# A change to a kernel

A Trainium2 kernel in raw Bass. Each change is traced through the code before it is run; then its result is given, and at the end why.

## The inputs

From the reference program:

~~~python
kernel_name = 'mk_gnn_preln_d2_gnn_r64_4d4f76'
~~~

The reference program's inputs, by name, type and shape:

~~~text
x: float32 [100000, 256]
src: int32 [25000]
dst: int32 [25000]
edge_weight: float32 [25000]
L0_gnn_W1: float32 [256, 256]
L0_gnn_b1: float32 [256]
L0_gnn_W2: float32 [256, 256]
L0_gnn_b2: float32 [256]
L0_gnn_W3: float32 [256, 256]
L0_gnn_b3: float32 [256]
~~~

## The kernel

This version passes the check below. Parts that the changes do not touch are left out, as marked.

~~~python
import concourse.bass as bass
from concourse import mybir
from contextlib import ExitStack
F32 = mybir.dt.float32
F16 = mybir.dt.float16
BF16 = mybir.dt.bfloat16
I32 = mybir.dt.int32
ALU = mybir.AluOpType
ACT = mybir.ActivationFunctionType
P = 128
N = 100000
D = 256
DC = D // P
E = 25000
EPS = 1e-5
ROWS = 512
DENSE = (N + ROWS - 1) // ROWS
NP_ = DENSE * ROWS
HI = NP_ // P
HC = (HI + P - 1) // P
HALF = HI // 2
PER = P - 1
TILES = 200
STEPS = TILES // 2
HT = (E + P - 1) // P
R = D + 2
SLOTS = 4
BIG = float(1 << 20)
MAGIC = 1.5 * (1 << 23)
assert STEPS % SLOTS == 0 and TILES * PER >= E and 2 * STEPS > DENSE and DENSE % SLOTS == 0
def gnn(nc, x, idx_ends, prev_ends, col_ends, row_ends, dst_nat, src_nat, weight_nat, W1, b1, W2, b2, W3, b3, out):
    ctx = ExitStack()
    with ctx:
        def sb(name, shape, dt=F32):
            return ctx.enter_context(nc.sbuf_tensor(name, shape, dt))
        def sem(name):
            return ctx.enter_context(nc.semaphore(name))
        def sems(name, n):
            return [sem(f"{name}{i}") for i in range(n)]
        node_table = nc.dram_tensor("node_table", (NP_, 2), F32).ap()
        plain = nc.dram_tensor("plain", (TILES * P, R), F32).ap()
        own_x = nc.dram_tensor("own_x", (TILES * P, D), F32).ap()
        cells = nc.dram_tensor("cells", (D * D, 1), F32).ap()
        key_rows = nc.dram_tensor("key_rows", (HT, P), F32).ap()
        V = [None] + [nc.dram_tensor(f"v{k}", (TILES * P, R), F32).ap() for k in (1, 2)]
        ident = sb("ident", [P, P])
        scanmat = sb("scanmat", [P, 2 * P + 1])
        ones = sb("ones", [P, P])
        iota = sb("iota", [P, HALF], F16)
        W = [sb(f"W{k}", [P, DC, D]) for k in (1, 2, 3)]
        WT = [sb(f"WT{k}", [P, DC, D]) for k in (1, 2)]
        W23 = sb("W23", [P, DC, D])
        W123 = sb("W123", [P, DC, D])
        bcol = sb("bcol", [P, 2, DC])
        beta = sb("beta", [1, 3, D])
        beta3 = sb("beta3", [P, D])
        bsum = sb("bsum", [1, 4, D])
        bparts = sb("bparts", [1, 3, D], BF16)
# ... lines 59 to 97 left out
        both = sb("both", [P, 8, 2])
# ... lines 99 to 114 left out
        S = sb("S", [P, 2, 2, P])
        own = sb("own", [P, SLOTS, 2, R])
        t1 = sb("t1", [P, 2, 2, R])
        vout = sb("vout", [P, SLOTS, 2, R])
        al = sb("al", [P, 2, 2, 4])
        tT = sb("tT", [P, 2 * DC * P])
        aT = sb("aT", [P, 2 * P])
        scat = sb("scat", [P, SLOTS, 4], I32)
        bank = [ctx.enter_context(nc.psum_tensor(f"bank{i}", [P, 512], F32)) for i in range(8)]
        tp, mm, pse = bank[0:2], bank[2:4], bank[4:8]
        s_idx = sem("s_idx")
        s_w = sem("s_w")
# ... lines 127 to 141 left out
        tg_ld = sems("tg_ld", SLOTS)
        v_ld = sems("v_ld", SLOTS)
        xd_ld = sems("xd_ld", SLOTS)
        out_sc = sems("out_sc", SLOTS)
        s_set = sem("s_set")
        s_pre = sem("s_pre")
        oh_ready = sem("oh_ready")
        oh_used = sem("oh_used")
        s_wt = sem("s_wt")
        s_banks = sem("s_banks")
        s_beta = sem("s_beta")
        s_hist = sem("s_hist")
        s_tot = sem("s_tot")
        s_tab = sem("s_tab")
        s_rep = sem("s_rep")
        scat_ready = sem("scat_ready")
        sidx_ready = sem("sidx_ready")
        pool_turn = sem("pool_turn")
        stats_done = sem("stats_done")
        sums_done = sem("sums_done")
        squares_done = sem("squares_done")
        var_ready = sem("var_ready")
        sqrt_ready = sem("sqrt_ready")
        recip_done = sem("recip_done")
        recip2_done = sem("recip2_done")
        recip3_done = sem("recip3_done")
        diff_done = sem("diff_done")
        scaled_done = sem("scaled_done")
        rs_ready = sem("rs_ready")
        nb_ready = sem("nb_ready")
        scale_ready = sem("scale_ready")
        norm_done = sem("norm_done")
        xn_ready = sem("xn_ready")
        tp_ready = sem("tp_ready")
        hT_ready = sem("hT_ready")
        mm_ready = sem("mm_ready")
        mm_used = sem("mm_used")
        S_ready = sem("S_ready")
        carry_ready = sem("carry_ready")
        ps_ready = sem("ps_ready")
        row_copied = sem("row_copied")
        ps_used = sem("ps_used")
        inv_ready = sem("inv_ready")
        t1_ready = sem("t1_ready")
        vout_ready = sem("vout_ready")
        al_ready = sem("al_ready")
        ttp_ready = sem("ttp_ready")
        tT_ready = sem("tT_ready")
        fin_mm = sem("fin_mm")
        fin_part = sem("fin_part")
        fin_ready = sem("fin_ready")
        s_inside = sem("s_inside")
        keys_st = sem("keys_st")
        weights_ld = sem("weights_ld")
        zero_ready = sem("zero_ready")
        zero_st = sem("zero_st")
        key_ld = sem("key_ld")
        same_ready = sem("same_ready")
        later_ready = sem("later_ready")
        cell_ready = sem("cell_ready")
        cell_copied = sem("cell_copied")
        cell_st = sem("cell_st")
        wm_ld = sem("wm_ld")
        l_x = sem("l_x")
        l_stats = sem("l_stats")
        l_sums = sem("l_sums")
        l_squares = sem("l_squares")
        l_var = sem("l_var")
        l_sqrt = sem("l_sqrt")
        l_rs = sems("l_rs", 4)
        l_nb = sem("l_nb")
        l_xn = sem("l_xn")
        l_tp = sem("l_tp")
        l_hT = sem("l_hT")
        l_mm = sem("l_mm")
        l_add = sem("l_add")
        l_st = sem("l_st")
        block = ctx.enter_context(nc.Block())
        def edge_pass(s):
            return s // STEPS + 1 if 0 <= s < 3 * STEPS else 0
        def is_dense(s):
            return 0 <= s < DENSE
        def kinds(s):
            return {"edge": [edge_pass(s - l) for l in range(5)], "dense": [is_dense(s - l) for l in range(5)],
                    "first": [edge_pass(s - l) > 0 and (s - l) % STEPS == 0 for l in range(5)],
                    "begins": s // SLOTS % GS if s // SLOTS % GS < 2 else 2}
        def walk(eng, step):
            groups, g = (3 * STEPS + SLOTS) // SLOTS, 0
            while g < groups:
                same = [kinds(SLOTS * g + p) for p in range(SLOTS)]
                e = g + 1
                while e < groups and [kinds(SLOTS * e + p) for p in range(SLOTS)] == same:
                    e += 1
                if e - g == 1:
                    for p in range(SLOTS):
                        step(SLOTS * g + p, g, p, same[p])
                else:
                    with eng.Fori(g, e) as i:
                        for p in range(SLOTS):
                            step(SLOTS * i + p, i, p, same[p])
                g = e
        def back(i, p, lag):
            return (i if p >= lag else i - 1), (p - lag) % SLOTS
        def wait_past(eng, semaphore, value):
            if not isinstance(value, int) or value > 0:
                eng.wait_ge(semaphore, value)
        GS = STEPS // SLOTS
        def in_pass(s, k):
            return s - (k - 1) * STEPS
        @block.sync
        def _(sp):
# ... lines 253 to 268 left out
            def wait(semaphore, value):
                sp.wait_ge(semaphore, value)
                sp.sem_inc(sp_turn, 1)
            def load_front(s, p, kd):
                row, slot_free = ROWS * s, 2 * s + 2
                k = kd["edge"][0]
                if k:
                    s1, edge_row = s + 1, 2 * P * in_pass(s, k)
                if kd["dense"][0]:
                    wait(mm_used, slot_free)
# ... lines 279 to 284 left out
            def load_plain(s, p, k):
                slot_free, rows = 2 * s + 2, bass.ds(2 * P * in_pass(s, k), 2 * P)
                wait(ps_ready, slot_free)
                wait(plain_st[p], 16 * GS)
                sp.dma_start(msg[:, p, :, :], plain[rows, :].rearrange("(u p) r -> p u r", p=P))\
                    .then_inc(plain_ld[p], 16)
            def load_own(s, i, p, k):
                s1, rows = s + 1, bass.ds(2 * P * in_pass(s, k), 2 * P)
                stored = 16 * (i - (k - 1) * GS + 1)
                vout_read = s - 3 if k == 2 else 2 * STEPS - 4 + p + 1
                wait(v_st[k - 1][p], stored)
                wait(t1_ready, s1)
                wait(vout_ready, vout_read)
                sp.dma_start(own[:, p, :, :], V[k - 1][rows, :].rearrange("(u p) r -> p u r", p=P))\
                    .then_inc(own_ld[p], 16)
            def load_own_x(s, p):
                free, rows = in_pass(s, 3) + 1, bass.ds(2 * P * in_pass(s, 3), 2 * P)
                wait(ox_st[p], 16 * GS)
                wait(fin_ready, free)
                sp.dma_start(xe[:, p, 2:4, :], own_x[rows, :].rearrange("(u p) r -> p u r", p=P))\
                    .then_inc(xd_ld[p], 16)
            def store(s, p, k, dense):
                row, passed = ROWS * s, 2 * s + 8 + 2
                if k in (1, 2):
                    edge_row, updated = 2 * P * in_pass(s, k), s + 1
                    rows = bass.ds(edge_row, 2 * P)
                    if k == 1:
# ... lines 312 to 321 left out
            def step(s, i, p, kd):
                k, k4 = kd["edge"][0], kd["edge"][4]
                load_front(s, p, kd)
                if k > 1 and k4 > 1:
                    load_plain(s, p, k)
                store(s - 4, p, k4, kd["dense"][4])
                if k > 1 and k4 <= 1:
                    load_plain(s, p, k)
                if k > 1:
                    load_own(s, i, p, k)
                if kd["edge"][2] == 3:
                    load_own_x(s - 2, back(i, p, 2)[1])
# ... lines 334 to 339 left out
            with sp.If(n_inside > 0):
                sp.dma_start(weights[:, :], weight_nat).then_inc(weights_ld, 16)
                sp.dma_start(key_rows.rearrange("t p -> p t"), key[:, :], allow_slow_non_contiguous=True)\
                    .then_inc(keys_st, 16)
                sp.wait_ge(zero_ready, 1)
# ... lines 345 to 361 left out
        def _(pool):
            pool.memset(ident[:, :], 0.0).then_inc(s_mem, 1)
            pool.memset(scanmat[:, 0:P], 1.0).then_inc(s_mem, 1)
            pool.memset(scanmat[:, P:2 * P], 0.0).then_inc(s_mem, 1)
# ... lines 366 to 368 left out
            pool.memset(bias_rhs[:, :], 0.0).then_inc(s_mem, 1)
            pool.memset(beta3[:, :], 0.0).then_inc(s_mem, 1)
            pool.memset(aT[:, :], 0.0).then_inc(s_mem, 1)
            pool.memset(hist[:, HI:HC * P], 0.0).then_inc(s_mem, 1)
            pool.memset(msg[:, :, :, D:R], 1.0).then_inc(s_mem, 1)
            pool.memset(hd[:, :, :, D:R], 1.0).then_inc(s_mem, 1)
            pool.memset(vout[:, :, :, D:R], 0.0).then_inc(s_mem, 1)
            pool.iota(iota[:, :], [[1, HALF]], base=0, channel_multiplier=0,
                      allow_small_or_imprecise_dtypes=True).then_inc(s_mem, 1)
            pool.wait_ge(s_mem, 14)
            for m in (ident[:, :], scanmat[:, P:2 * P]):
                pool.affine_select(out=m, in_=m, compare_op=ALU.not_equal, fill=1.0, base=0,
                                   pattern=[[-1, P]], channel_multiplier=1).then_inc(s_const, 1)
# ... lines 382 to 388 left out
            def gather(to, table, index, ready, bound=None):
                pool.indirect_dma_start(out=to, out_offset=None, in_=table,
                                        in_offset=bass.IndirectOffsetOnAxis(ap=index, axis=0),
                                        bounds_check=bound, oob_is_err=False).then_inc(ready, 16)
            def step(s, i, p, kd):
                k = kd["edge"][0]
                if k:
                    col = pool.snap(in_pass(s, k)) if not isinstance(s, int) else in_pass(s, k)
                    if k == 1:
                        wait_past(pool, xe_ld[p], 64 * i)
# ... lines 399 to 430 left out
                if kd["edge"][4] == 3:
# ... lines 432 to 439 left out
                    pool.wait_ge(scat_ready, t + 1)
                    pool.wait_ge(fin_ready, t + 1 + 4)
                    turn()
                    for u in range(2):
                        pool.indirect_dma_start(out=out, out_offset=bass.IndirectOffsetOnAxis(ap=scat[:, p, 2 + u:3 + u], axis=0),
                                                in_=osb[:, p, u, :], in_offset=None, bounds_check=node_bound,
                                                oob_is_err=False).then_inc(out_sc[p], 16)
            def turn():
                pool.sem_inc(pool_turn, 1)
# ... lines 449 to 453 left out
            with pool.If(n_inside > 0):
# ... lines 455 to 459 left out
                with pool.Fori(0, HT) as t:
# ... lines 461 to 464 left out
                    pool.indirect_dma_start(out=cells, out_offset=bass.IndirectOffsetOnAxis(ap=cell_col[:, 0:1], axis=0),
                                            in_=weight_col[:, 0:1], in_offset=None, bounds_check=cell_bound,
                                            oob_is_err=False).then_inc(cell_st, 16)
                    pool.wait_ge(cell_st, 16 * t + 16)
                    turn()
        @block.vector
        def _(dve):
            v = nc.vector
            count = [0]
            def link(ins):
                count[0] += 1
                ins.then_inc(s_set, 1)
                dve.wait_ge(s_set, count[0])
            dve.sem_inc(mm_used, 8)
            dve.sem_inc(S_ready, 4)
            dve.sem_inc(t1_ready, 4)
            dve.sem_inc(fin_ready, 4)
            dve.wait_ge(s_dnat, 16)
            v.tensor_scalar(hilo[:, 0, :], dnat[:, :], 8, None, ALU.logical_shift_right)
# ... lines 484 to 486 left out
            def onehots(i, j, c):
                dve.wait_ge(oh_used, 4 * i + j + 1)
                v.tensor_scalar(ohi[:, j, :], iota[:, 0:HALF], hilof[:, 0, bass.ds(c, 1)], None, ALU.is_equal)
                v.tensor_scalar(olo[:, j, :], iota[:, 0:2 * P], hilof[:, 1, bass.ds(c, 1)], None, ALU.is_equal)\
                    .then_inc(oh_ready, 1)
# ... lines 492 to 545 left out
            def named(ins, done, s):
                ins.then_inc(done, 1)
                dve.wait_ge(done, s + 1)
            def add(s, p, k):
                dve.wait_ge(mm_ready, 2 * s + k + 1)
                v.tensor_tensor(osb[:, p, 2 * k:2 * k + 2, :], mm[k][:, :].rearrange("p (j d) -> p j d", j=2),
                                xin[:, p, 2 * k:2 * k + 2, :], ALU.add).then_inc(mm_used, 1)
            def step(s, i, p, kd):
                q = p % 2
                (i1, p1), (i2, p2), (i3, p3) = (back(i, p, lag) for lag in (1, 2, 3))
                k, k2 = kd["edge"][0], kd["edge"][2]
                dense = kd["dense"][0]
                n = 8 if k == 1 else 4 if dense else 0
                hi = 12 if k2 == 1 else 10 if k == 1 else 4 if dense else 0
                if n:
                    dve.wait_ge(x_ld[p], 16 * (i + 1))
# ... lines 562 to 579 left out
                if k == 1:
                    v.tensor_copy(idx_slots[:, bass.ds(in_pass(s, 1), 1), 0:2].rearrange("p a k -> p (a k)"),
                                  tg[:, p, :, 1])
                if k2 == 1:
                    dve.wait_ge(carry_ready, 2 * (s - 2) + 2)
                    v.tensor_scalar(vv[:, 10:11], pse[2 * q][:, D + 1:D + 2], 1.0, None, ALU.add)
                    dve.wait_ge(ps_ready, 2 * (s - 2) + 8 + 2)
                    ins = v.tensor_scalar(vv[:, 11:12], pse[2 * q + 1][:, D + 1:D + 2], 1.0, None, ALU.add)
                if n:
                    dve.wait_ge(squares_done, s + 1)
                    dve.wait_ge(scaled_done, s + 1)
                    ins = v.scalar_tensor_tensor(vv[:, 0:n], square[:, 0:n], 0.25, scaled[:, 0:n], ALU.mult, ALU.add)
                if hi:
                    ins.then_inc(var_ready, 1)
                if kd["dense"][2]:
                    wait_past(dve, o_st[p2], 16 * i2)
                    add(s - 2, p2, 0)
                if hi:
                    dve.wait_ge(sqrt_ready, s + 1)
                    v.reciprocal(y[:, 0:hi], sq[:, q, 0:hi]).then_inc(recip_done, 1)
                if k:
                    dve.wait_ge(drow_ld[p], 16 * (i + 1))
                    dve.wait_ge(ps_ready, 2 * s + 6)
                    v.tensor_tensor(S[:, q, :, :], drow[:, p, :].rearrange("p (u e) -> p u e", u=2),
                                    col_sb[:, bass.ds(2 * in_pass(s, k), 2)].rearrange("p (u a) -> p u a", a=1)
                                    .broadcast_to([P, 2, P]), ALU.is_equal).then_inc(S_ready, 1)
                if hi:
                    dve.wait_ge(recip_done, s + 1)
                    v.scalar_tensor_tensor(yy[:, 0:hi], y[:, 0:hi], -0.5, y[:, 0:hi], ALU.mult, ALU.mult)\
                        .then_inc(recip2_done, 1)
                if hi:
                    dve.wait_ge(recip2_done, s + 1)
                    named(v.tensor_tensor(yyv[:, 0:hi], yy[:, 0:hi], vv[:, 0:hi], ALU.mult), recip3_done, s)
                    named(v.scalar_tensor_tensor(rs[:, q, 0:hi], yyv[:, 0:hi], 1.5, y[:, 0:hi], ALU.add, ALU.mult),
                          rs_ready, s)
                if k == 1:
                    v.tensor_tensor(rs[:, q, 4:6], rs[:, q, 4:6], rs[:, q, 8:10], ALU.mult).then_inc(scale_ready, 1)
                    if k2 == 1:
                        keep(s - 2, q)
                    dve.wait_ge(scale_ready, s + 1)
                elif k2 == 1:
                    keep(s - 2, q)
                if n:
                    v.scalar_tensor_tensor(nb[:, q, 0:n], both[:, 0:n, 0], -0.5, rs[:, q, 0:n], ALU.mult, ALU.mult)\
                        .then_inc(nb_ready, 1)
                if k2:
                    update(s - 2, i2, p2, q, k2, kd)
                if k2 == 3:
                    dve.wait_ge(ttp_ready, in_pass(s - 2, 3) + 1)
                    wait_past(dve, fin_mm, in_pass(s - 2, 3))
                    v.tensor_copy(aT[0:3, :], tp[1][0:3, 0:2 * P]).then_inc(al_ready, 1)
                if kd["edge"][3] == 3:
                    dve.wait_ge(xd_ld[p3], 16 * (i3 - 2 * GS + 1))
                    wait_past(dve, out_sc[p3], 32 * (i3 - 2 * GS))
                    dve.wait_ge(o_st[p3], 16 * (DENSE // SLOTS))
                    dve.wait_ge(fin_mm, in_pass(s - 3, 3) + 1)
                    for u in range(2):
                        last = v.scalar_tensor_tensor(
                            osb[:, p3, u, :], mm[p3 % 2][:, u * D:(u + 1) * D],
                            dinv_all[:, bass.ds(2 * in_pass(s - 3, 3) + u, 1)], xe[:, p3, 2 + u, :], ALU.mult, ALU.add)
                    last.then_inc(fin_ready, 1)
                if kd["dense"][2]:
                    add(s - 2, p2, 1)
            def keep(s, q):
                cols = bass.ds(2 * s, 2)
                v.tensor_copy(dinv_all[:, cols], rs[:, q, 10:12])
                v.tensor_copy(deg_all[:, cols], vv[:, 10:12])
            def update(s, i, p, q, k, kd):
                cols = bass.ds(2 * in_pass(s, k), 2)
                if k < 3:
                    wait_past(dve, vout_ready, s - 1)
                else:
                    dve.wait_ge(vout_ready, 2 * STEPS)
                    wait_past(dve, ttp_ready, in_pass(s, 3) - 1)
                if k == 1:
                    v.tensor_tensor(inv[:, q, :], rs[:, q, 10:12], rs[:, q, 10:12], ALU.mult)
                else:
                    if k == 2:
                        v.tensor_tensor(inv[:, q, :], dinv_all[:, cols], dinv_all[:, cols], ALU.mult)
                    dve.wait_ge(own_ld[p], 16 * (i - GS + 1))
                    if k == 3:
                        v.tensor_tensor(al[:, q, :, 0:2], own[:, p, :, D:R],
                                        deg_all[:, cols].rearrange("p (u a) -> p u a", a=1).broadcast_to([P, 2, 2]),
                                        ALU.mult)
                        v.tensor_tensor(al[:, q, :, 2], dinv_all[:, cols], deg_all[:, cols], ALU.mult)
                for u in range(2):
                    if u == 1 and (kd["first"][1] or not kd["edge"][1]):
                        dve.wait_ge(ps_ready, 2 * s + 8 + 2)
                    else:
                        dve.wait_ge(carry_ready, 2 * s + 2 + u)
                    ps = pse[2 * q + u][:, 0:D + 1]
                    if k == 1:
                        last = v.scalar_tensor_tensor(t1[:, q, u, 0:D + 1], hd[:, p, u, 0:D + 1],
                                                      rs[:, q, 10 + u:11 + u], ps, ALU.mult, ALU.add)
                    else:
                        last = v.tensor_tensor(t1[:, q, u, 0:D + 1], ps, own[:, p, u, 0:D + 1], ALU.add)
                last.then_inc(t1_ready, 1)
            walk(dve, step)
            dve.wait_ge(s_inside, 1)
            n_inside = dve.value_load(inside[0:1, 0:1], min_val=0, max_val=E)
            with dve.If(n_inside > 0):
                for p in range(SLOTS):
                    dve.wait_ge(out_sc[p], 32 * GS)
                v.memset(osb[:, 0, 0:2, :], 0.0).then_inc(zero_ready, 1)
                with dve.Fori(0, HT) as t:
                    dve.wait_ge(key_ld, 16 * t + 16)
                    v.scalar_tensor_tensor(same_key[:, :], key_row[:, :], key[:, bass.ds(t, 1)], scanmat[:, 0:P],
                                           ALU.is_equal, ALU.mult).then_inc(same_ready, 1)
                    dve.wait_ge(same_ready, t + 1)
                    v.tensor_reduce(later[:, :], same_key[:, :], mybir.AxisListType.X, ALU.max).then_inc(later_ready, 1)
                    dve.wait_ge(later_ready, t + 1)
                    v.scalar_tensor_tensor(cell[:, bass.ds(t, 1)], later[:, :], BIG, key[:, bass.ds(t, 1)],
                                           ALU.mult, ALU.add).then_inc(cell_ready, 1)
                dve.wait_ge(zero_st, 16)
                with dve.Fori(0, DENSE) as t:
                    dve.wait_ge(l_x, 16 * t + 16)
                    for j in range(4):
                        last = v.bn_stats(st[:, j, :], xin[:, 0, j, :])
                    named(last, l_stats, t)
# ... lines 699 to 703 left out
                        .then_inc(l_var, 1)
                    dve.wait_ge(l_sqrt, t + 1)
                    named(v.reciprocal(y[:, 0:4], sq[:, 0, 0:4]), l_rs[0], t)
                    named(v.scalar_tensor_tensor(yy[:, 0:4], y[:, 0:4], -0.5, y[:, 0:4], ALU.mult, ALU.mult), l_rs[1], t)
                    named(v.tensor_tensor(yyv[:, 0:4], yy[:, 0:4], vv[:, 0:4], ALU.mult), l_rs[2], t)
                    named(v.scalar_tensor_tensor(rs[:, 0, 0:4], yyv[:, 0:4], 1.5, y[:, 0:4], ALU.add, ALU.mult), l_rs[3], t)
                    v.scalar_tensor_tensor(nb[:, 0, 0:4], both[:, 0:4, 0], -0.5, rs[:, 0, 0:4], ALU.mult, ALU.mult)\
                        .then_inc(l_nb, 1)
                    dve.wait_ge(l_mm, t + 1)
                    for k in range(2):
                        last = v.tensor_tensor(osb[:, 0, 2 * k:2 * k + 2, :], mm[k][:, :].rearrange("p (j d) -> p j d", j=2),
                                               xin[:, 0, 2 * k:2 * k + 2, :], ALU.add)
                    last.then_inc(l_add, 1)
        @block.scalar
        def _(act):
            a = nc.scalar
            act.sem_inc(norm_done, 4)
            act.wait_ge(s_pre, 1)
            a.activation(WT[1][:, :, :].rearrange("p c n -> p (c n)"), bank[0][:, :], ACT.Copy)
            a.activation(WT[0][:, :, :].rearrange("p c n -> p (c n)"), bank[1][:, :], ACT.Copy).then_inc(s_wt, 1)
            act.wait_ge(s_pre, 4)
            a.activation(W23[:, :, :].rearrange("p c n -> p (c n)"), bank[2][:, :], ACT.Copy).then_inc(s_wt, 1)
            act.wait_ge(s_pre, 5)
            a.activation(W123[:, :, :].rearrange("p c n -> p (c n)"), bank[3][:, :], ACT.Copy)
            a.activation(beta[0:1, 0:2, :].rearrange("p c n -> p (c n)"), bank[4][0:1, 0:2 * D], ACT.Copy).then_inc(s_wt, 1)
            act.wait_ge(s_beta, 1)
            for k in range(3):
                act.dma_start(beta3[k:k + 1, :], beta[0:1, k, :]).then_inc(s_rows, 16)
                for j in range(2):
                    act.dma_start(bias_rhs[k:k + 1, j * D:(j + 1) * D], bparts[0:1, k, :]).then_inc(s_rows, 16)
            def copy_row(frm, to):
                a.activation(to, frm, ACT.Copy).then_inc(carry_ready, 1)
            def update(s, i, p, q, k):
                if k == 1:
                    wait_past(act, v_st[1][p], 16 * i)
                else:
                    act.wait_ge(v_st[1][p], 16 * GS)
                    wait_past(act, v_st[2][p], 16 * (i - GS))
                act.wait_ge(t1_ready, s + 1 + 4)
                if k == 2:
                    a.activation(vout[:, p, :, D + 1:R], own[:, p, :, D:D + 1], ACT.Copy)
                for u in range(2):
                    last = a.activation(vout[:, p, u, 0:D + 1], t1[:, q, u, 0:D + 1], ACT.Copy,
                                        scale=inv[:, q, u:u + 1])
                last.then_inc(vout_ready, 1)
            def evac(s, k):
                act.wait_ge(tp_ready, 2 * s + k + 1 + 4)
                wait_past(act, mm_ready, 2 * s + k - 1)
                a.activation(hT[:, k, :], tp[k][:, :], ACT.Relu).then_inc(hT_ready, 1)
            def step(s, i, p, kd):
                q = p % 2
                (i1, p1), (i2, p2) = back(i, p, 1), back(i, p, 2)
                k, k1, k2 = kd["edge"][0:3]
                hi = 12 if k2 == 1 else 10 if k == 1 else 4 if kd["dense"][0] else 0
                if hi:
                    act.wait_ge(var_ready, s + 1)
                    a.activation(sq[:, q, 0:hi], vv[:, 0:hi], ACT.Sqrt).then_inc(sqrt_ready, 1)
                if k == 1:
                    act.dma_start(own_x[bass.ds(2 * P * s, 2 * P), :].rearrange("(u p) r -> p u r", p=P),
                                  xe[:, p, 2:4, :]).then_inc(ox_st[p], 16)
                if kd["first"][1]:
                    wait_past(act, carry_ready, 2 * (s - 1))
                    act.sem_inc(carry_ready, 1)
                    if k2:
                        update(s - 2, i2, p2, q, k2)
                if k1 and not kd["first"][1]:
                    if k1 > 1:
                        act.wait_ge(v_ld[p1], 32 * (i1 - GS + 1))
                    else:
                        act.wait_ge(norm_done, s + 4)
                    act.wait_ge(ps_ready, 2 * (s - 2) + 8 + 2)
                    copy_row(pse[2 * q + 1][0:1, 0:R], msg[0:1, p1, 0, :])
                if kd["dense"][1]:
                    evac(s - 1, 0)
                if k1:
                    if kd["first"][1] and k1 > 1:
                        act.wait_ge(v_ld[p1], 32 * (i1 - GS + 1))
                    if kd["first"][1] and k1 == 1:
                        act.wait_ge(norm_done, s + 4)
                    act.wait_ge(ps_ready, 2 * (s - 1) + 8 + 1)
                    copy_row(pse[2 * (p1 % 2)][0:1, 0:R], msg[0:1, p1, 1, :])
                if k2 == 3:
                    act.wait_ge(ttp_ready, in_pass(s - 2, 3) + 1)
                    wait_past(act, fin_mm, in_pass(s - 2, 3))
                    a.activation(tT[:, :], tp[0][:, :], ACT.Copy).then_inc(tT_ready, 1)
                if kd["dense"][1]:
                    evac(s - 1, 1)
                if kd["dense"][0]:
                    act.wait_ge(tp_ready, 2 * s + 2)
                    act.wait_ge(nb_ready, s + 1)
                    for j in range(4):
                        last = a.activation(xn[:, q, j, :], xin[:, p, j, :], ACT.Relu, scale=rs[:, q, j:j + 1],
                                            bias=nb[:, q, j:j + 1])
                    last.then_inc(xn_ready, 1)
                if k == 1:
                    wait_past(act, plain_st[p], 16 * i)
                    act.wait_ge(t1_ready, s + 1)
                    act.wait_ge(nb_ready, s + 1)
                    for j in range(4):
                        to = msg[:, p, j, 0:D] if j < 2 else hd[:, p, j - 2, 0:D]
                        a.activation(to, xe[:, p, j, :], ACT.Relu, scale=rs[:, q, 4 + j:5 + j], bias=nb[:, q, 4 + j:5 + j])
                    a.activation(msg[:, p, :, D], rs[:, q, 8:10], ACT.Copy).then_inc(norm_done, 1)
                if k2 in (1, 2) and not kd["first"][1]:
                    update(s - 2, i2, p2, q, k2)
            walk(act, step)
            act.wait_ge(s_inside, 1)
            n_inside = act.value_load(inside[0:1, 0:1], min_val=0, max_val=E)
            with act.If(n_inside > 0):
                with act.Fori(0, DENSE) as t:
                    act.wait_ge(l_var, t + 1)
                    a.activation(sq[:, 0, 0:4], vv[:, 0:4], ACT.Sqrt).then_inc(l_sqrt, 1)
                    act.wait_ge(l_nb, t + 1)
                    for j in range(4):
                        last = a.activation(xn[:, 0, j, :], xin[:, 0, j, :], ACT.Relu, scale=rs[:, 0, j:j + 1],
                                            bias=nb[:, 0, j:j + 1])
                    last.then_inc(l_xn, 1)
                    act.wait_ge(l_tp, t + 1)
                    for k in range(2):
                        last = a.activation(hT[:, k, :], tp[k][:, :], ACT.Copy)
                    last.then_inc(l_hT, 1)
        @block.tensor
        def _(pe):
            t = nc.tensor
            pe.sem_inc(ps_ready, 8)
            pe.sem_inc(tp_ready, 4)
            pe.sem_inc(oh_used, 4)
            pe.wait_ge(s_const, 3)
            pe.wait_ge(s_w, 6 * 16)
            for w, b in ((W[1], 0), (W[0], 1)):
                for kc in range(DC):
                    for mc in range(DC):
                        o = (kc * DC + mc) * P
                        last = t.transpose(bank[b][:, o:o + P], w[:, mc, kc * P:(kc + 1) * P], ident[:, :])
            last.then_inc(s_pre, 1)
            def product(b, lhsT, rhs, wide):
                for mc in range(DC):
                    for kc in range(DC):
                        last = t.matmul(bank[b][:, mc * D:(mc + 1) * D], lhsT[:, kc, mc * P:(mc + 1) * P], rhs[:, kc, :],
                                        start=kc == 0, stop=kc == DC - 1)
                return last
            def histogram(i, j, start, stop):
                pe.wait_ge(oh_ready, 4 * i + j + 1)
                t.matmul(bank[5][:, 0:HALF], olo[:, j, 0:P], ohi[:, j, :], start=start, stop=stop)
                t.matmul(bank[6][:, 0:HALF], olo[:, j, P:2 * P], ohi[:, j, :], start=start, stop=stop)\
                    .then_inc(oh_used, 1)
            for j in range(SLOTS):
                histogram(0, j, j == 0, False)
            with pe.Fori(1, HT // SLOTS - 1) as i:
                for j in range(SLOTS):
                    histogram(i, j, False, False)
            for j in range(SLOTS):
                histogram(HT // SLOTS - 1, j, False, j == SLOTS - 1)
            pe.wait_ge(s_hist, 1)
            pe.wait_ge(s_wt, 1)
            for c in range(HC):
                last = t.matmul(bank[c][:, 0:2 * P + 1], hist[:, c * P:(c + 1) * P], scanmat[:, :], start=True, stop=True)
            last.then_inc(s_pre, 1)
            pe.wait_ge(s_tot, 1)
            t.matmul(bank[7][:, 0:HC], scanmat[:, 0:P], rowtot[:, :], start=True, stop=True)
            t.matmul(bank[7][:, 8:8 + HC], ones[:, :], rowtot[:, :], start=True, stop=True)
            t.matmul(bank[7][:, 16:17], ones[:, :], few[:, :], start=True, stop=True).then_inc(s_pre, 1)
            pe.wait_ge(s_banks, 1)
            product(2, WT[1], W[2], D).then_inc(s_pre, 1)
# ... lines 867 to 871 left out
                                    start=kc == 0, stop=kc == DC - 1)
            last.then_inc(s_pre, 1)
            pe.wait_ge(s_wt, 3)
            pe.wait_ge(s_tab, 1)
            pe.wait_ge(s_rows, 9 * 16)
            def transposes(s, q, k):
                pe.wait_ge(xn_ready, s + 1)
                wait_past(pe, hT_ready, 2 * s + k - 1)
                for j in range(2):
                    for c in range(DC):
                        o = (j * DC + c) * P
                        last = t.transpose(tp[k][:, o:o + P], xn[:, q, 2 * k + j, c * P:(c + 1) * P], ident[:, :])
                last.then_inc(tp_ready, 1)
            def dense(s, k):
                pe.wait_ge(hT_ready, 2 * s + k + 1)
                pe.wait_ge(mm_used, 2 * s + 7 + k)
                t.matmul(mm[k][:, :], ones_b[:, :], bias_rhs[:, :], start=True, stop=False)
                for j in range(2):
                    for c in range(DC):
                        o = (j * DC + c) * P
                        last = t.matmul(mm[k][:, j * D:(j + 1) * D], hT[:, k, o:o + P], W123[:, c, :],
                                        start=False, stop=j == 1 and c == DC - 1)
                last.then_inc(mm_ready, 1)
            def sums(s, i, p, k, first, u):
                q = p % 2
                pe.wait_ge(S_ready, s + 4 + 1)
                if first and u == 0:
                    if k == 1:
                        pe.wait_ge(norm_done, s + 4 + 1)
                    else:
                        pe.wait_ge(v_ld[p], 32 * (i - GS + 1))
                pe.wait_ge(carry_ready, 2 * s + 1 + u)
                pe.wait_ge(t1_ready, s + 3)
                t.matmul(pse[2 * q + u][:, 0:R], S[:, q, u, :], msg[:, p, u, :], start=True, stop=True)\
                    .then_inc(ps_ready, 1)
            def step(s, i, p, kd):
                q = p % 2
                i1, p1 = back(i, p, 1)
                k1, k2 = kd["edge"][1], kd["edge"][2]
                if kd["dense"][1]:
                    transposes(s - 1, p1 % 2, 0)
                if kd["dense"][2]:
                    dense(s - 2, 1)
                if k2 == 3:
                    pe.wait_ge(t1_ready, s - 2 + 4 + 1)
                    wait_past(pe, tT_ready, in_pass(s - 2, 3))
                    wait_past(pe, al_ready, in_pass(s - 2, 3))
                    for u in range(2):
                        t.transpose(tp[1][0:3, u * P:(u + 1) * P], al[:, q, u, 0:3], ident[:, :])
                        for c in range(DC):
                            o = (u * DC + c) * P
                            last = t.transpose(tp[0][:, o:o + P], t1[:, q, u, c * P:(c + 1) * P], ident[:, :])
                    last.then_inc(ttp_ready, 1)
                if k1:
                    sums(s - 1, i1, p1, k1, kd["first"][1], 0)
                if kd["dense"][1]:
                    transposes(s - 1, p1 % 2, 1)
                    dense(s - 1, 0)
                if k1:
                    sums(s - 1, i1, p1, k1, kd["first"][1], 1)
                if k2 == 3:
                    pe.wait_ge(tT_ready, in_pass(s - 2, 3) + 1)
                    pe.wait_ge(al_ready, in_pass(s - 2, 3) + 1)
                    pe.wait_ge(fin_ready, in_pass(s - 4, 3) + 1 + 4)
                    for u in range(2):
                        for c in range(DC):
                            o = (u * DC + c) * P
                            t.matmul(mm[q][:, u * D:(u + 1) * D], tT[:, o:o + P], W123[:, c, :], start=c == 0, stop=False)
                        last = t.matmul(mm[q][:, u * D:(u + 1) * D], aT[:, u * P:(u + 1) * P], beta3[:, :],
                                        start=False, stop=True)
                    last.then_inc(fin_mm, 1)
            walk(pe, step)
            pe.wait_ge(s_inside, 1)
            n_inside = pe.value_load(inside[0:1, 0:1], min_val=0, max_val=E)
            with pe.If(n_inside > 0):
                pe.wait_ge(wm_ld, 16)
                with pe.Fori(0, DENSE) as n:
                    pe.wait_ge(l_xn, n + 1)
                    for k in range(2):
                        for j in range(2):
                            for c in range(DC):
                                o = (j * DC + c) * P
                                last = t.transpose(tp[k][:, o:o + P], xn[:, 0, 2 * k + j, c * P:(c + 1) * P], ident[:, :])
                    last.then_inc(l_tp, 1)
                    pe.wait_ge(l_hT, n + 1)
                    for k in range(2):
                        for j in range(2):
                            for c in range(DC):
                                o = (j * DC + c) * P
                                last = t.matmul(mm[k][:, j * D:(j + 1) * D], hT[:, k, o:o + P], Wm[:, c, :],
                                                start=c == 0, stop=c == DC - 1)
                    last.then_inc(l_mm, 1)
def kernel(**inputs):
    import numpy as np
    import concourse.bacc as bacc
    from concourse.bass_utils import run_bass_kernel_spmd
    x = np.asarray(inputs["x"])
    src, dst, weight = (np.asarray(inputs[n]) for n in ("src", "dst", "edge_weight"))
    xp = np.zeros((NP_, D), x.dtype)
    xp[:N] = x
    d = np.full(TILES * PER + 2, N, np.int32)
    d[0], d[1:E + 1], d[-1] = -1, dst, N + 2
    sr = np.full(TILES * PER + 2, N + 1, np.int32)
    sr[1:E + 1] = src
    tile = np.arange(TILES)[::-1, None] * PER + 1
    lane = np.arange(1, P)[None, :] - 1
    def tiles(first, others):
        return np.concatenate([first, others], axis=1)
    own = tiles(d[tile], d[tile + lane])
    prev = tiles(d[tile], d[tile + lane - 1])
    col = tiles(d[tile + PER], d[tile + lane])
    srcs = tiles(np.full((TILES, 1), N + 1, np.int32), sr[tile + lane])
    def by_tiles(a, fill):
        return np.ascontiguousarray(np.concatenate([a, np.full(HT * P - E, fill, a.dtype)]).reshape(HT, P).T)
    def steps(a):
        return a.reshape(STEPS, 2, P).transpose(2, 0, 1)
    arrays = {
        "x": xp,
# ... lines 990 to 997 left out
    for n in ("W1", "b1", "W2", "b2", "W3", "b3"):
        a = np.asarray(inputs["L0_gnn_" + n])
        arrays[n] = np.ascontiguousarray(a.reshape(DC, P).T if n in ("b1", "b2") else a)
    nc = bacc.Bacc("TRN2", target_bir_lowering=False, num_devices=1)
    args = [nc.dram_tensor("in_" + n, a.shape, mybir.dt.from_np(a.dtype), kind="ExternalInput").ap()
            for n, a in arrays.items()]
    out = nc.dram_tensor("out", (NP_, D), F32, kind="ExternalOutput").ap()
    gnn(nc, *args, out)
    r = run_bass_kernel_spmd(nc, [{"in_" + n: a for n, a in arrays.items()}], core_ids=[0])
    return r.results[0]["out"][:N]
~~~

## The check

Each version is built for the chip and then run in the instruction-level simulator with its race detector on. The run must end, and the outputs must be finite and agree with the reference within bounds. A version can fail by a data race, a semaphore race, a deadlock, NaN or inf, wrong values, a read of memory that it has not written, or a refusal by the build. The simulator fills memory that was never written with NaN and refuses most reads of bytes that still belong to an earlier tile.

## Change 1, to the kernel above

~~~diff
--- before.py
+++ after.py
@@ -184,9 +184,9 @@
         inv_ready = sem("inv_ready")
         t1_ready = sem("t1_ready")
         vout_ready = sem("vout_ready")
-        al_ready = sem("al_ready")
+        tT1_ready = sem("tT1_ready")
         ttp_ready = sem("ttp_ready")
-        tT_ready = sem("tT_ready")
+        tT0_ready = sem("tT0_ready")
         fin_mm = sem("fin_mm")
         fin_part = sem("fin_part")
         fin_ready = sem("fin_ready")
@@ -625,9 +625,10 @@
                 if k2:
                     update(s - 2, i2, p2, q, k2, kd)
                 if k2 == 3:
-                    dve.wait_ge(ttp_ready, in_pass(s - 2, 3) + 1)
+                    dve.wait_ge(ttp_ready, 2 * in_pass(s - 2, 3) + 2)
                     wait_past(dve, fin_mm, in_pass(s - 2, 3))
-                    v.tensor_copy(aT[0:3, :], tp[1][0:3, 0:2 * P]).then_inc(al_ready, 1)
+                    v.tensor_copy(aT[0:3, :], tp[1][0:3, 2 * P:4 * P])
+                    v.tensor_copy(tT[:, DC * P:2 * DC * P], tp[1][:, 0:DC * P]).then_inc(tT1_ready, 1)
                 if kd["edge"][3] == 3:
                     dve.wait_ge(xd_ld[p3], 16 * (i3 - 2 * GS + 1))
                     wait_past(dve, out_sc[p3], 32 * (i3 - 2 * GS))
@@ -650,7 +651,7 @@
                     wait_past(dve, vout_ready, s - 1)
                 else:
                     dve.wait_ge(vout_ready, 2 * STEPS)
-                    wait_past(dve, ttp_ready, in_pass(s, 3) - 1)
+                    wait_past(dve, ttp_ready, 2 * in_pass(s, 3) - 2)
                 if k == 1:
                     v.tensor_tensor(inv[:, q, :], rs[:, q, 10:12], rs[:, q, 10:12], ALU.mult)
                 else:
@@ -775,6 +776,10 @@
                     copy_row(pse[2 * q + 1][0:1, 0:R], msg[0:1, p1, 0, :])
                 if kd["dense"][1]:
                     evac(s - 1, 0)
+                if k2 == 3:
+                    act.wait_ge(ttp_ready, 2 * in_pass(s - 2, 3) + 1)
+                    wait_past(act, fin_mm, in_pass(s - 2, 3))
+                    a.activation(tT[:, 0:DC * P], tp[0][:, 0:DC * P], ACT.Copy).then_inc(tT0_ready, 1)
                 if k1:
                     if kd["first"][1] and k1 > 1:
                         act.wait_ge(v_ld[p1], 32 * (i1 - GS + 1))
@@ -782,10 +787,6 @@
                         act.wait_ge(norm_done, s + 4)
                     act.wait_ge(ps_ready, 2 * (s - 1) + 8 + 1)
                     copy_row(pse[2 * (p1 % 2)][0:1, 0:R], msg[0:1, p1, 1, :])
-                if k2 == 3:
-                    act.wait_ge(ttp_ready, in_pass(s - 2, 3) + 1)
-                    wait_past(act, fin_mm, in_pass(s - 2, 3))
-                    a.activation(tT[:, :], tp[0][:, :], ACT.Copy).then_inc(tT_ready, 1)
                 if kd["dense"][1]:
                     evac(s - 1, 1)
                 if kd["dense"][0]:
@@ -914,32 +915,37 @@
                     dense(s - 2, 1)
                 if k2 == 3:
                     pe.wait_ge(t1_ready, s - 2 + 4 + 1)
-                    wait_past(pe, tT_ready, in_pass(s - 2, 3))
-                    wait_past(pe, al_ready, in_pass(s - 2, 3))
+                    wait_past(pe, tT0_ready, in_pass(s - 2, 3))
+                    wait_past(pe, tT1_ready, in_pass(s - 2, 3))
+                    for c in range(DC):
+                        last = t.transpose(tp[0][:, c * P:(c + 1) * P], t1[:, q, 0, c * P:(c + 1) * P], ident[:, :])
+                    last.then_inc(ttp_ready, 1)
                     for u in range(2):
-                        t.transpose(tp[1][0:3, u * P:(u + 1) * P], al[:, q, u, 0:3], ident[:, :])
-                        for c in range(DC):
-                            o = (u * DC + c) * P
-                            last = t.transpose(tp[0][:, o:o + P], t1[:, q, u, c * P:(c + 1) * P], ident[:, :])
+                        t.transpose(tp[1][0:3, (2 + u) * P:(3 + u) * P], al[:, q, u, 0:3], ident[:, :])
+                    for c in range(DC):
+                        last = t.transpose(tp[1][:, c * P:(c + 1) * P], t1[:, q, 1, c * P:(c + 1) * P], ident[:, :])
                     last.then_inc(ttp_ready, 1)
                 if k1:
                     sums(s - 1, i1, p1, k1, kd["first"][1], 0)
                 if kd["dense"][1]:
                     transposes(s - 1, p1 % 2, 1)
                     dense(s - 1, 0)
+                if k2 == 3:
+                    pe.wait_ge(fin_ready, in_pass(s - 4, 3) + 1 + 4)
+                    pe.wait_ge(tT0_ready, in_pass(s - 2, 3) + 1)
+                    results(s - 2, q, 0)
                 if k1:
                     sums(s - 1, i1, p1, k1, kd["first"][1], 1)
                 if k2 == 3:
-                    pe.wait_ge(tT_ready, in_pass(s - 2, 3) + 1)
-                    pe.wait_ge(al_ready, in_pass(s - 2, 3) + 1)
-                    pe.wait_ge(fin_ready, in_pass(s - 4, 3) + 1 + 4)
-                    for u in range(2):
-                        for c in range(DC):
-                            o = (u * DC + c) * P
-                            t.matmul(mm[q][:, u * D:(u + 1) * D], tT[:, o:o + P], W123[:, c, :], start=c == 0, stop=False)
-                        last = t.matmul(mm[q][:, u * D:(u + 1) * D], aT[:, u * P:(u + 1) * P], beta3[:, :],
-                                        start=False, stop=True)
-                    last.then_inc(fin_mm, 1)
+                    results(s - 2, q, 1).then_inc(fin_mm, 1)
+            def results(s, q, u):
+                for c in range(DC):
+                    o = (u * DC + c) * P
+                    t.matmul(mm[q][:, u * D:(u + 1) * D], tT[:, o:o + P], W123[:, c, :], start=c == 0, stop=False)
+                if u == 0:
+                    pe.wait_ge(tT1_ready, in_pass(s, 3) + 1)
+                return t.matmul(mm[q][:, u * D:(u + 1) * D], aT[:, u * P:(u + 1) * P], beta3[:, :],
+                                start=False, stop=True)
             walk(pe, step)
             pe.wait_ge(s_inside, 1)
             n_inside = pe.value_load(inside[0:1, 0:1], min_val=0, max_val=E)
~~~

### Trace

1. The diff, hunk by hunk.
 - Semaphores: `al_ready` becomes `tT1_ready`, `tT_ready` becomes `tT0_ready`. The count is unchanged.
 - DVE step: waits `ttp_ready` at 2n+2 (n = `in_pass(s - 2, 3)`), copies `aT` from `tp[1][0:3, 256:512]` and `tT[:, 256:512]` from `tp[1][:, 0:256]`, then increments `tT1_ready`.
 - DVE `update`: the reuse wait on `ttp_ready` becomes 2n-2.
 - ACT step: copies only `tT[:, 0:256]` from `tp[0]`, at `ttp_ready` 2n+1, now ahead of the second `copy_row`.
 - PE step: transposes come in two parts with two `ttp_ready` increments; `results(.., 0)` moves between the two `sums`, `results(.., 1)` follows them.

2. Shapes. `tT` has 2*DC*P = 512 columns. ACT fills 0:256 and DVE 256:512. `results` reads o = (u*2+c)*128: 0 and 128 for u=0, 256 and 384 for u=1. PE puts the u=0 transposes in `tp[0]` columns 0:256, the u=1 ones in `tp[1]` columns 0:256, and `al` in `tp[1][0:3, 256:384]` and `[384:512]`. `aT` has 256 columns and reads exactly these. All are F32, and DVE and ACT may read PSUM and write SBUF. Every byte has a writer under the right index.

3. Counts of `ttp_ready`. Trip n=0 (s=202) gives 1, then 2. ACT waits for 1, DVE for 2. A middle trip n=50 gives 101 and 102, and the waits are 101 and 102. The last, n=99 (s=301), gives 199 and 200, with waits 199 and 200. Only PE increments it, in order, so no other increment can meet these waits.

4. Reuse of `t1[:, q]` and `al[:, q]`. Does `wait_past(dve, ttp_ready, 2 * in_pass(s, 3) - 2)` cover the last reader? Here `s` is already s-2, so the argument is trip n, and the previous user of q is trip n-2. Its second increment brings the count to 2(n-1) = 2n-2. At n=0 and 1 the values are -2 and 0 and are skipped; both lie in group 50, unrolled because `begins` isolates it. Covered.

5. Reuse of `tp`. PE waits for `tT0_ready` and `tT1_ready` at n before writing either bank, so trip n-1's ACT read of `tp[0]` and DVE reads of `tp[1]` are done. `tT1_ready` rides on the second of two DVE copies. Does it cover the `aT` copy? The Trainium skill calls VectorE's queue strict FIFO, with a next op held until the pipe empties; the kernel also signals `t1_ready` on the later of two writes. Covered.

6. Bank conflict: while ACT reads `tp[0]` after the first increment, PE writes `tp[1]`, another bank. DVE touches `tp[1]` only after the second increment, which follows the `al` and t1 transposes. ACT does not read `tp[1]` in pass 3; its `evac` work ends with the dense steps, since DENSE = 196 and the last lagged one is step 197, well before 202. No conflict.

7. Reuse of `tT` and `aT`. ACT and DVE both wait `fin_mm` at n before writing. PE increments `fin_mm` on the last matmul of `results(.., 1)`, and matmuls complete in program order, so all reads of trip n-1 are past.

8. Reads by PE. `results(.., 0)` starts after `tT0_ready` n+1; before the `aT` matmul, `pe.wait_ge(tT1_ready, in_pass(s, 3) + 1)` runs. `results(.., 1)` has no wait of its own, but reads `tT[:, 256:512]` and `aT` later in the same PE stream, behind that wait. Closed.

9. `mm[q]`. Its previous reader is the DVE final for n-2, at DVE step s-1 (lag 3). PE waits `fin_ready` at (n-2)+1+4 = n+3; the initial 4 plus n-1 finals gives n+3 when n-2 is done. At n=0 the value is 3, met by the initial 4. The final of n-1 reads the other `mm` bank. DVE's final waits `fin_mm`, raised only after u=1, so it cannot read a half-finished bank.

10. Accumulation. Is u=0's partial sum disturbed by the split? The Trainium skill says a first matmul clears bits, not data, over the whole bank. The u=0 group is complete with `stop=True` before u=1 starts at c=0, and the intervening `sums` writes `pse`, a different bank. The sums stand.

11. Deadlock, the main question: PE now delays `sums(s-1, 1)` behind tT0(n), tT1(n) and final(n-2). Does any of those need `sums(s-1, 1)`?
 - ACT step s: the first `copy_row` waits `ps_ready` 2(s-2)+10, that is `sums(s-2, 1)`, from PE step s-1. It raises `carry_ready` to 2(s-1)+1. Then tT0 waits for PE's first transposes and `fin_mm` n, both earlier. Only then comes the second `copy_row`, needing `sums(s-1, 0)`.
 - DVE step s: S waits `ps_ready` 2s+6, which is sums through s-2. `update` u=0 needs carry 2(s-2)+2, and u=1 needs 2(s-2)+3, which is ACT's first copy, placed before tT0. It raises `t1_ready`, PE transposes, and DVE makes tT1.
 - PE: transposes need `t1_ready` s+3; `sums(s-1, 0)` needs the first carry; `results(.., 0)` follows; `sums(s-1, 1)` then needs the second carry, whose copy is held only by `sums(s-1, 0)`. No cycle.

12. Final(n-2) at DVE step s-1 needs `xd_ld`, issued by SP at step s-2, where `load_own_x` waits `fin_ready` n-1, that is a final four trips earlier still. `out_sc` concerns the slot's previous scatter, four trips back. `load_plain(s-2)` needs sums only through s-5. Pool's gather waits and parts of SP are left out; the printed waits close no loop.

13. Ends. At s=201 `first[1]` holds but k2 is 2, so the moved ACT block is absent. At s=301 k1 is 0: no copies or sums, and `update` u=1 uses `ps_ready` 2*299+10, given at PE step 300. `results(299, ..)` runs both halves. The late branch reuses `tp` and `mm` after DVE's waits on `out_sc`. `results` is defined after `step` but before `walk` calls it.

14. Weighing: no fault was found. The riskiest new access is PE's read of `tT[:, 256:512]` and `aT` in `results(.., 1)` without a wait of its own, closed by the `tT1_ready` wait inside `results(.., 0)`. The new PE ordering is the other risk, closed by ACT copying tT0 after the first carry and before the second. The forecast is a pass, with some doubt left for the unseen Pool and SP lines.

Verdict before the run: it passes the check (chance of passing: 88 in 100).

### Result

The version passed the check.

## Why change 1 passed

A near version failed with a data race:

~~~text
PsumBankConflict: PSUM bank conflict (core 0): Activation READ(bank0) and the earlier DVE READ(bank0) both use PSUM bank 0, partitions 0-31, and nothing orders them: the earlier instruction is DVE instruction #5499 and engine Activation is only synchronized with DVE instructions through #5498.
Prior Instruction I-4014 : DVE TensorCopy wait:S[ttp_ready]>=1 out=[dt.float32@aT_set:[[256, 3], [1, 256]]] in=[dt.float32@bank0_set+256:[[512, 3], [1, 256]]]  update:S[al_ready]++1
[cut]
~~~

From that version to this one (the hunks that bear on the fault; 4 others are left out):

~~~diff
--- before.py
+++ after.py
@@ -626,7 +626,8 @@
                     update(s - 2, i2, p2, q, k2, kd)
                 if k2 == 3:
-                    dve.wait_ge(ttp_ready, 2 * in_pass(s - 2, 3) + 1)
+                    dve.wait_ge(ttp_ready, 2 * in_pass(s - 2, 3) + 2)
                     wait_past(dve, fin_mm, in_pass(s - 2, 3))
-                    v.tensor_copy(aT[0:3, :], tp[0][0:3, 2 * P:4 * P]).then_inc(al_ready, 1)
+                    v.tensor_copy(aT[0:3, :], tp[1][0:3, 2 * P:4 * P])
+                    v.tensor_copy(tT[:, DC * P:2 * DC * P], tp[1][:, 0:DC * P]).then_inc(tT1_ready, 1)
                 if kd["edge"][3] == 3:
                     dve.wait_ge(xd_ld[p3], 16 * (i3 - 2 * GS + 1))
@@ -747,8 +748,4 @@
                                         scale=inv[:, q, u:u + 1])
                 last.then_inc(vout_ready, 1)
-            def transposed(s, u):
-                act.wait_ge(ttp_ready, 2 * in_pass(s, 3) + u + 1)
-                wait_past(act, fin_mm, in_pass(s, 3))
-                a.activation(tT[:, u * DC * P:(u + 1) * DC * P], tp[u][:, 0:DC * P], ACT.Copy).then_inc(tT_ready, 1)
             def evac(s, k):
                 act.wait_ge(tp_ready, 2 * s + k + 1 + 4)
@@ -781,5 +778,7 @@
                     evac(s - 1, 0)
                 if k2 == 3:
-                    transposed(s - 2, 0)
+                    act.wait_ge(ttp_ready, 2 * in_pass(s - 2, 3) + 1)
+                    wait_past(act, fin_mm, in_pass(s - 2, 3))
+                    a.activation(tT[:, 0:DC * P], tp[0][:, 0:DC * P], ACT.Copy).then_inc(tT0_ready, 1)
                 if k1:
                     if kd["first"][1] and k1 > 1:
@@ -919,11 +916,11 @@
                 if k2 == 3:
                     pe.wait_ge(t1_ready, s - 2 + 4 + 1)
-                    wait_past(pe, tT_ready, 2 * in_pass(s - 2, 3))
-                    wait_past(pe, al_ready, in_pass(s - 2, 3))
+                    wait_past(pe, tT0_ready, in_pass(s - 2, 3))
+                    wait_past(pe, tT1_ready, in_pass(s - 2, 3))
                     for c in range(DC):
-                        t.transpose(tp[0][:, c * P:(c + 1) * P], t1[:, q, 0, c * P:(c + 1) * P], ident[:, :])
+                        last = t.transpose(tp[0][:, c * P:(c + 1) * P], t1[:, q, 0, c * P:(c + 1) * P], ident[:, :])
+                    last.then_inc(ttp_ready, 1)
                     for u in range(2):
-                        last = t.transpose(tp[0][0:3, (2 + u) * P:(3 + u) * P], al[:, q, u, 0:3], ident[:, :])
-                    last.then_inc(ttp_ready, 1)
+                        t.transpose(tp[1][0:3, (2 + u) * P:(3 + u) * P], al[:, q, u, 0:3], ident[:, :])
                     for c in range(DC):
                         last = t.transpose(tp[1][:, c * P:(c + 1) * P], t1[:, q, 1, c * P:(c + 1) * P], ident[:, :])
~~~

Splitting the transposes lets ACT begin on the first half while PE and DVE handle the rest, so the likeliest break is two engines in one PSUM bank × quadrant. Separate banks prevent it. PE now sends the three-row `al` transposes to `tp[1][0:3, ...]`. DVE takes both `aT` and `tT[:, DC * P:2 * DC * P]` from `tp[1]` after `ttp_ready` 2n+2, when PE has finished that bank. ACT reads only `tp[0]`, after 2n+1.

The near version put `al` into `tp[0]` columns 256:512. At `ttp_ready` 2n+1 it released DVE's `aT` copy and ACT's `transposed(s - 2, 0)`, both from bank 0. The message names the DVE copy: `S[ttp_ready]>=1`, input `bank0_set+256`, partitions 0-31. It gives ACT's side only as a read of bank 0, with the instruction's line cut; likely it is that copy of columns 0:256. Disjoint columns and two reads do not help.

The rule is in the message, and the Trainium skill's page on PSUM agrees: ScalarE and VectorE reads of one bank × quadrant collide at disjoint columns too. The kernel before the change kept ACT on `tp[0]` and DVE on `tp[1]`. PE's next-trip waits on `tT0_ready` and `tT1_ready` cover reuse. This version on a chip: not run.

The trace in hindsight. The forecast was right. Step 6 decided it: ACT reads `tp[0]`, DVE `tp[1]`.

Step 5, "a next op held until the pipe empties": the Vector page says an op that is not held starts earlier, and its model does not hold this copy, since both copies start in quadrant 0 throughout.

Step 6, "the last lagged one is step 197": the last `evac` is at step 196.

Step 11, "held only by `sums(s-1, 0)`": the second `copy_row` also queues behind ACT's `tT0` copy, with its `ttp_ready` and `fin_mm` waits. The absence of a cycle stands.

Step 12, "needs sums only through s-5": 2(s-2)+2 less the initial 8 is 2(s-5), so through s-6.

Step 12 left Pool and some SP waits unseen; the run settles those for the simulator.

To carry over. When one PSUM evacuation is split between ScalarE and VectorE, list which bank each engine reads after each semaphore value; reads of disjoint columns in one bank × quadrant still conflict unless they are ordered.
